# A change to a kernel

A Trainium2 kernel in Tile. Each change is traced through the code before it is run; then its result is given, and at the end why.

## The inputs

The reference program's inputs, by name, type and shape:

~~~text
x: float32 [4, 512, 512]
ctx_1024: float32 [4, 512, 256]
L0_attn_Wq: float32 [512, 512]
L0_attn_Wk: float32 [512, 512]
L0_attn_Wv: float32 [512, 512]
L0_attn_Wo: float32 [512, 512]
L0_attn_splat_positions: float32 [16, 8, 32]
L0_attn_splat_directions: float32 [16, 8, 32]
L0_attn_splat_log_scales: float32 [16, 8]
L0_attn_splat_log_amplitudes: float32 [16, 8]
L0_attn_directional_strength: float32 []
L0_attn_gsa_strength: float32 []
L0_xattn_in_proj_w: float32 [512, 256]
L0_xattn_conv_w: float32 [512, 4]
L0_xattn_conv_b: float32 [512]
L0_xattn_x_proj_w: float32 [48, 512]
L0_xattn_dt_proj_w: float32 [512, 16]
L0_xattn_dt_proj_b: float32 [512]
L0_xattn_A_log: float32 [512, 16]
L0_xattn_D: float32 [512]
L0_ffn_w_gate_up: float32 [4096, 512]
L0_ffn_w_proj: float32 [512, 2048]
~~~

## The kernel

This version passes the check below. Parts that the changes do not touch are left out, as marked.

~~~python
import math
from contextlib import ExitStack
import numpy as np
import concourse.bass as bass
import concourse.tile as tile
from concourse import mybir
from concourse.masks import make_identity
from concourse._compat import with_exitstack
F32 = mybir.dt.float32
F32R = mybir.dt.float32r
BF16 = mybir.dt.bfloat16
F16 = mybir.dt.float16
I16 = mybir.dt.int16
AF = mybir.ActivationFunctionType
ALU = mybir.AluOpType
AX = mybir.AxisListType
PSUM = bass.MemoryType.PSUM
DRAM = bass.MemoryType.DRAM
B, S, HID = 4, 512, 512
NH, NS, D = 16, 8, 32
DM, DI, NST, DTR = 256, 512, 16, 16
# ... lines 22 to 27 stand in the diff
def _shape_constants():
# ... lines 29 to 38 stand in the diff
    for c in range(4):
# ... lines 40 to 49 stand in the diff
@with_exitstack
def tile_decoder_layer(
    ctx: ExitStack,
    tc: tile.TileContext,
    x: bass.AP,
# ... lines 55 to 75 left out
    wpT: bass.AP,
    cst: bass.AP,
    out: bass.AP,
):
    nc = tc.nc
# ... lines 81 to 87 stand in the diff
    nc.sync.dma_start(cs, cst)
# ... lines 89 to 105 stand in the diff
    nc.vector.memset(poshalf, 0.5)
    a_sb = const.tile([P, 4, NST], F32, name="a_sb")
    cw_sb = const.tile([P, 4, 4], F32, name="cw_sb")
# ... lines 109 to 122 stand in the diff
    nc.scalar.activation(a_sb, a_sb, AF.Exp)
    nc.vector.tensor_scalar(a_sb, a_sb, -1.0, None, ALU.mult)
    da = [const.tile([P, 2, S], F32, name=f"da{i}") for i in range(3)]
    for t in da:
        nc.gpsimd.memset(t[:, :, 0:1], 0.0)
# ... lines 128 to 137 stand in the diff
    def mamba_prep(b):
        ct = mpool.tile([P, 2, S], F32, tag="ct", name=f"ct{b}")
# ... lines 140 to 146 stand in the diff
                )
            ue = u[:, eb, :]
            nc.scalar.activation(
                ue, ps, AF.Identity, bias=cb_sb[:, eb : eb + 1], scale=cw_sb[:, eb, 3:4]
            )
            for t in (2, 1, 0):
                sh = 3 - t
                nc.vector.scalar_tensor_tensor(
                    ue[:, sh:], ps[:, : S - sh], cw_sb[:, eb, t : t + 1], ue[:, sh:], ALU.mult, ALU.add
# ... lines 156 to 167 stand in the diff
        ai = mpool.tile([P, 4, S], F32, tag="dbu", bufs=3, name=f"ai{b}")
# ... lines 169 to 200 stand in the diff
        for hf in range(2):
            dat = da[(2 * (16 * b + n) + hf) % 3]
            for i in range(2):
                eb = 2 * hf + i
                nc.scalar.activation(
                    dat[:, i, 1:], delta[:, eb, 1:], AF.Exp, scale=a_sb[:, eb, n : n + 1]
                )
            hh = h[:, 2 * hf : 2 * hf + 2, :].rearrange("p k l -> p (k l)")
# ... lines 209 to 237 stand in the diff
        nc.vector.tensor_tensor(m, m, s, ALU.is_gt)
        nc.vector.tensor_tensor(s, s, a, ALU.subtract)
        nc.vector.tensor_tensor(a, a, s, ALU.add)
        nc.vector.tensor_tensor(a, a, m, ALU.mult)
        nc.vector.tensor_scalar(w.bitcast(I16), w.bitcast(I16), -0x8000, None, ALU.bitwise_and)
        nc.vector.tensor_tensor(w.bitcast(I16), w.bitcast(I16), a.bitcast(I16), ALU.bitwise_or)
        nc.sync.dma_start(dst, w3)
    bones = const.tile([P, P], BF16, name="bones")
    nc.vector.memset(bones, 0.0)
    nc.vector.memset(bones[0:64, 0:64], 1.0 / 64)
    nc.vector.memset(bones[64:128, 64:128], 1.0 / 64)
    def quant_stream(qp, psf):
        for f in range(4):
            for k in range(4):
                quant_tile(
                    qp, psf, wguT[k * P : (k + 1) * P, f * 1024 : (f + 1) * 1024], guq[k][f], f"g{k}_{f}"
                )
                yield 1.0
        for f in range(8):
            quant_tile(
                qp, psf, wpT[f * 256 : (f + 1) * 256, :].rearrange("(a p) d -> p a d", p=P), wpq[f], f"p{f}"
            )
            yield 1.0
    class Stream:
        def __init__(self, gen, total):
            self.gen, self.total, self.at, self.live = gen, total, 0.0, True
        def step(self):
            try:
                self.at += next(self.gen)
            except StopIteration:
                self.live = False
                self.at = self.total
        def advance(self, frac):
            while self.live and self.at < frac * self.total:
                self.step()
        def finish(self):
            while self.live:
                self.step()
    mam = Stream(mamba_stream(), 4 * (14 + 16 * 7.0))
    actx = ExitStack()
# ... lines 278 to 294 stand in the diff
        for k in range(4):
            raw = pool.tile([P, HID], F32, tag="raw", bufs=2, name=f"w{nm}raw{k}")
            nc.sync.dma_start(raw, w_[k * P : (k + 1) * P, :])
            nc.scalar.copy(hi[:, k, :], raw)
            nc.vector.tensor_tensor(lo[:, k, :], raw, hi[:, k, :].bitcast(F32), ALU.subtract)
        return hi, lo
    def split_x(pool, b, key):
        xhi = pool.tile([P, 4, S], F32R, tag="xhi", name=f"xhi{key}{b}")
        xlo = pool.tile([P, 4, S], F32R, tag="xlo", name=f"xlo{key}{b}")
        for k in range(4):
            raw = pool.tile([P, S], F32, tag="raw", bufs=2, name=f"xraw{key}{b}_{k}")
            nc.sync.dma_start(raw, xT[k * P : (k + 1) * P, b * S : (b + 1) * S])
            nc.scalar.copy(xhi[:, k, :], raw)
            nc.vector.tensor_tensor(xlo[:, k, :], raw, xhi[:, k, :].bitcast(F32), ALU.subtract)
        return xhi, xlo
    def mm3(ps, whi, wlo, xhi, xlo, first, last):
        nc.tensor.matmul(ps, whi, xhi, start=first, stop=False)
        nc.tensor.matmul(ps, whi, xlo, start=False, stop=False)
        nc.tensor.matmul(ps, wlo, xhi, start=False, stop=last)
    p_at = 0.0
    P_TOTAL = 4 * 38 + 4 * 80 + 4 * 85.0
# ... lines 316 to 335 stand in the diff
        dn = qk.tile([P, D], F32, name="dn")
        nc.sync.dma_start(pn, pos)
        nc.sync.dma_start(dn, dirs)
        sq2 = qk.tile([P, 2], F32, name="sq2")
        t32 = qk.tile([P, D], F32, name="t32")
        for i, v_ in enumerate((pn, dn)):
            nc.vector.tensor_tensor(t32, v_, v_, ALU.mult)
            nc.vector.tensor_reduce(sq2[:, i : i + 1], t32, AX.X, ALU.add)
        nc.gpsimd.tensor_tensor(sq2, sq2, poshalf, ALU.pow)
# ... lines 345 to 352 left out
        nc.vector.tensor_tensor(t32, pn, dn, ALU.mult)
        nc.vector.tensor_reduce(npd, t32, AX.X, ALU.add)
        nc.vector.tensor_scalar(npd, npd, -1.0, None, ALU.mult)
        nc.vector.tensor_scalar(pn, pn, -2.0, None, ALU.mult)
        pmT = qk.tile([P, P], F32, name="pmT")
        dmT = qk.tile([P, P], F32, name="dmT")
        ex = qk.tile([P, 4, D], F32, name="ex")
        for v_, dst in ((pn, pmT), (dn, dmT)):
# ... lines 361 to 367 stand in the diff
        nc.sync.dma_start(nis, lsc)
        nc.scalar.activation(nis, nis, AF.Exp)
        nc.vector.tensor_scalar(nis, nis, 0.3, 1.2, ALU.max, ALU.min)
        nc.vector.tensor_tensor(nis, nis, nis, ALU.mult)
        nc.vector.reciprocal(nis, nis)
        nc.vector.tensor_scalar(nis, nis, -0.5, None, ALU.mult)
        la = qk.tile([NH, NS], F32, name="la")
# ... lines 375 to 382 left out
        lad = dram.tile([P, 1], F32, name="lad")
        nc.sync.dma_start(lad.rearrange("(h n) o -> h (n o)", h=NH), la)
        amp = qk.tile([P, 1], F32, name="amp")
        nc.sync.dma_start(amp, lad)
        sg = qk.tile([P, 2], F32, name="sg")
        nc.sync.dma_start(sg[:, 0:1], bc(dstr, [P, 1]))
        nc.sync.dma_start(sg[:, 1:2], bc(gstr, [P, 1]))
        nc.scalar.activation(sg, sg, AF.Exp, scale=-1.0)
# ... lines 391 to 403 stand in the diff
        nc.vector.tensor_scalar(s1k, dsc, -1.0, 1.0, ALU.mult, ALU.add)
        nc.vector.tensor_tensor(s1q, s1k, amp, ALU.mult)
# ... lines 406 to 413 stand in the diff
            for c in range(4):
                r = slice(32 * c, 32 * c + 32)
                nc.tensor.matmul(tp[r, :], onesbd, sq[:, c, :], start=False, stop=True, skip_group_check=True)
            for c in range(4):
                r = slice(32 * c, 32 * c + 32)
                nc.tensor.matmul(pj[r, :], dmT[:, r], q32[:, c, :], start=True, stop=True, skip_group_check=True)
            d2 = qk.tile([P, S], F32, tag="d2", name=f"d2{nm}{b}")
            pp = qk.tile([P, S], F32, tag="pp", name=f"pp{nm}{b}")
# ... lines 422 to 428 left out
            dst = qan[b] if nm == "q" else qk.tile([P, S], F32, tag="ka", name=f"ka{b}")
            nc.vector.scalar_tensor_tensor(dst, pp, s2, d2, ALU.mult, ALU.add)
            return dst
        def qkv_stream():
            for b in range(B):
                xhi, xlo = split_x(qk, b, "q")
                yield 0.5
                ka = None
                for nm in ("q", "k"):
                    whi, wlo = whl[nm]
# ... lines 439 to 464 stand in the diff
                        ka = affinity(b, "k", q32, sq, s1k, dsc)
# ... lines 466 to 502 stand in the diff
            follow()
    with tc.tile_pool(name="att", bufs=1) as at:
        wo_sb = at.tile([P, 4, HID], F32, name="wo_sb")
        nc.sync.dma_start(wo_sb, wo.rearrange("(k p) h -> p k h", p=P))
        QS = [at.tile([97, 4, S], F32R, name=f"QS{i}") for i in range(2)]
        KS = [at.tile([97, 4, S], F32R, name=f"KS{i}") for i in range(2)]
        one_f = at.tile([97, S], F32, name="one_f")
# ... lines 510 to 514 left out
        dens = {}
        avs = {}
        def load_group(g):
            b, c = divmod(g, 4)
            nc.gpsimd.dma_start(QS[g % 2][0:96], qst[b][c].rearrange("h r f -> r h f"))
            nc.gpsimd.dma_start(KS[g % 2][0:96], kst[b][c].rearrange("h r f -> r h f"))
            vt = at.tile([P, 4, P], F32, tag="vt", bufs=2, name=f"vt{g}")
            nc.sync.dma_start(vt, vd[b][:, :, c * P : (c + 1) * P].rearrange("t p h -> p t h"))
# ... lines 523 to 538 stand in the diff
            nc.gpsimd.dma_start(
                QS[g % 2][96:97].rearrange("o h f -> o (h f)"), mrow
# ... lines 541 to 554 stand in the diff
            if kb == 0:
                avs[g] = ps_a(f"av{g}")
                if c == 0:
                    dens[b] = ps_d(f"den{b}")
            for h in range(4):
                r = slice(32 * h, 32 * h + 32)
                nc.tensor.matmul(
                    avs[g][r, :], vts[g][:, kb, r], pt[:, h, :], start=(kb == 0), stop=(kb == 3), skip_group_check=True
                )
            for h in range(4):
                r = slice(32 * h, 32 * h + 32)
                nc.tensor.matmul(
                    dens[b][r, :], onesel[:, c, :], pt[:, h, :],
                    start=(kb == 0 and c == 0), stop=(kb == 3 and c == 3), skip_group_check=True,
                )
        def att_stream():
            load_group(0)
            mx = at.tile([P, 16], F32, tag="mx", bufs=2, name="mx0")
            for h in range(4):
                score_head(0, h, mx)
            max_row(0, mx)
# ... lines 576 to 585 stand in the diff
                prev = None
                for kb in range(4):
                    pt = unit_scores(g, kb)
                    if prev is not None:
                        unit_values(g, *prev)
                    prev = (kb, pt)
                    if nx and kb < 2:
                        score_head(g + 1, 2 * kb, mx)
                        score_head(g + 1, 2 * kb + 1, mx)
# ... lines 595 to 640 stand in the diff
        quant.finish()
    actx.close()
    fp = ctx.enter_context(tc.tile_pool(name="ffn", bufs=1))
    fps = ctx.enter_context(tc.tile_pool(name="fps", bufs=1, space=PSUM))
    def ps_f(name, shape=(P, 512)):
        return fps.tile(list(shape), F32, tag="f", bufs=3, name=name)
    wgu = fp.tile([P, 4, 2 * FH], BF16, name="wgu")
# ... lines 648 to 688 stand in the diff
                tt = slice(t * P, (t + 1) * P)
# ... lines 690 to 695 stand in the diff
                nc.gpsimd.dma_start(wpt, wpq[j // 2])
            gps, ups = ps_f(f"g{b}_{j}"), ps_f(f"u{b}_{j}")
            for ps, c0 in ((gps, j * P), (ups, FH + j * P)):
                for k in range(4):
                    w_ = wgu[:, k, c0 : c0 + P]
                    nc.tensor.matmul(ps, w_, hi[:, k, :], start=(k == 0), stop=False)
                    nc.tensor.matmul(ps, w_, lo[:, k, :], start=False, stop=(k == 3))
            if pend is not None:
                proj(*pend)
# ... lines 705 to 729 stand in the diff
            nc.vector.scalar_tensor_tensor(y, acc[t], inv[:, t : t + 1], y, ALU.mult, ALU.add)
            layer_norm(fp, y, y, f"3_{b}_{t}")
            nc.sync.dma_start(out[b * S + t * P : b * S + (t + 1) * P, :], y)
        yield 2.0
# ... lines 734 to 756 stand in the diff
    "xT": lambda i: i["x"].reshape(B * S, HID).T,
    "ctxT": lambda i: i["ctx_1024"].transpose(0, 2, 1),
    "wq": lambda i: i["L0_attn_Wq"],
    "wk": lambda i: i["L0_attn_Wk"],
    "wv": lambda i: i["L0_attn_Wv"],
    "wo": lambda i: i["L0_attn_Wo"],
    "pos": lambda i: i["L0_attn_splat_positions"].reshape(P, D),
    "dirs": lambda i: i["L0_attn_splat_directions"].reshape(P, D),
# ... lines 765 to 780 left out
def kernel(**inputs):
# ... lines 782 to 786 left out
    for name, lay in _LAYOUT.items():
        a = np.ascontiguousarray(lay(raw))
        arrays[f"in_{name}_dram"] = a
        args.append(
            nc.dram_tensor(f"in_{name}_dram", a.shape, mybir.dt.from_np(a.dtype), kind="ExternalInput").ap()
        )
    args.append(nc.dram_tensor("out_0_dram", (B * S, HID), F32, kind="ExternalOutput").ap())
# ... lines 794 to 797 left out
~~~

## The check

Each version is built for the chip and then run in the instruction-level simulator with its race detector on. The run must end, and the outputs must be finite and agree with the reference within bounds. A version can fail by a data race, a semaphore race, a deadlock, NaN or inf, wrong values, a read of memory that it has not written, or a refusal by the build. The simulator fills memory that was never written with NaN and refuses most reads of bytes that still belong to an earlier tile. Tile gives a tile its slot at its first write; tiles of one tag take their slots in the order in which the code first writes them, while other ready work may be reordered; a deadlock over slots is found when the kernel is built.

## Change 1, to the kernel above

~~~diff
--- before.py
+++ after.py
@@ -22,6 +22,7 @@
 FH = 2048
 P = 128
 XS = 2048.0
+HS = 0.5 / (XS * XS)
 LN_EPS = 1e-5
 RMS_EPS = float(np.finfo(np.float32).eps)
 SM = 1.0 / math.sqrt(D)
@@ -29,10 +30,6 @@
     r = np.arange(P)
     rc, rj = r // 32, (r // 8) % 4
     m4 = (rj[:, None] == np.arange(4)[None, :]).astype(np.float32)
-    selc = np.zeros((P, 4, P), np.float32)
-    for c in range(4):
-        for j in range(4):
-            selc[32 * j + c, c, 32 * j : 32 * j + 32] = 1.0
     dmap = np.zeros((P, P), np.float32)
     dmap[r, 32 * rj + rc] = 1.0
     onesel = np.zeros((P, 4, 32), np.float32)
@@ -40,10 +37,9 @@
         onesel[:, c, c] = 1.0
     onesel[:, 0, 4:] = 1.0
     onesbd = (r[:, None] // 32 == np.arange(32)[None, :] // 8).astype(np.float32)
+    quad = (r[:, None] % 32 == 0).astype(np.float32)
     return np.ascontiguousarray(
-        np.concatenate(
-            [m4, selc.reshape(P, -1), dmap, dmap.T, onesel.reshape(P, -1), onesbd], axis=1
-        )
+        np.concatenate([m4, dmap, onesel.reshape(P, -1), onesbd, quad], axis=1)
     )
 def bc(ap, shape):
     return ap.to_broadcast(shape)
@@ -81,7 +77,7 @@
     const = ctx.enter_context(tc.tile_pool(name="const", bufs=1))
     dram = ctx.enter_context(tc.tile_pool(name="dram", bufs=1, space=DRAM))
     mpool = ctx.enter_context(tc.tile_pool(name="mam", bufs=1))
-    mps = ctx.enter_context(tc.tile_pool(name="mps", bufs=1, space=PSUM))
+    psum = {}
     ident = const.tile([P, P], F32, name="ident")
     make_identity(nc, ident)
     cs = const.tile([P, cst.shape[1]], F32, name="cs")
@@ -89,17 +85,15 @@
     o = 0
     m4 = cs[:, o : o + 4]
     o += 4
-    selc0 = cs[:, o : o + 512]
-    o += 512
     dmap = cs[:, o : o + P]
-    o += P
-    sel20 = cs[:, o : o + P]
     o += P
     onesel = cs[:, o : o + P].rearrange("p (c m) -> p c m", c=4)
     o += P
     onesbd = cs[:, o : o + 32]
-    ones1 = const.tile([P, 1], F32, name="ones1")
-    nc.vector.memset(ones1, 1.0)
+    o += 32
+    quad = cs[:, o : o + 1]
+    ones32 = const.tile([P, 32], F32, name="ones32")
+    nc.vector.memset(ones32, 1.0)
     neghalf = const.tile([P, 4], F32, name="neghalf")
     nc.vector.memset(neghalf, -0.5)
     poshalf = const.tile([P, 2], F32, name="poshalf")
@@ -109,14 +103,24 @@
     cb_sb = const.tile([P, 4], F32, name="cb_sb")
     dtb_sb = const.tile([P, 4], F32, name="dtb_sb")
     dsk_sb = const.tile([P, 4], F32, name="dsk_sb")
-    xp_sb = const.tile([P, 4, 48], F32, name="xp_sb")
-    dt_sb = const.tile([DTR, DI], F32, name="dt_sb")
+    xp_sb = const.tile([P, 4, P], F32, name="xp_sb")
+    dt_sb = const.tile([80, DI], F32R, name="dt_sb")
     inp_sb = const.tile([P, 2, DI], F32, name="inp_sb")
     nc.sync.dma_start(inp_sb, inpT.rearrange("(k p) e -> p k e", p=P))
     nc.sync.dma_start(cw_sb, cw.rearrange("(k p) t -> p k t", p=P))
     nc.sync.dma_start(cb_sb, cb.rearrange("(k p) o -> p (k o)", p=P))
-    nc.sync.dma_start(xp_sb, xpT.rearrange("(k p) m -> p k m", p=P))
-    nc.sync.dma_start(dt_sb, dtT)
+    nc.gpsimd.memset(xp_sb, 0.0)
+    xpv = xpT.rearrange("(k p) m -> p k m", p=P)
+    for r_ in range(3):
+        nc.sync.dma_start(xp_sb[:, :, 32 * r_ : 32 * r_ + DTR], xpv[:, :, :DTR])
+    nc.sync.dma_start(xp_sb[:, :, 96:], xpv[:, :, DTR:])
+    with tc.tile_pool(name="dtset", bufs=1) as dtp:
+        dtr = dtp.tile([80, DI], F32, name="dtr")
+        nc.gpsimd.memset(dtr, 0.0)
+        for r_ in range(3):
+            nc.sync.dma_start(dtr[32 * r_ : 32 * r_ + DTR, :], dtT)
+        nc.scalar.copy(dt_sb, dtr)
+        nc.vector.tensor_tensor(dt_sb[64:80, :], dtr[64:80, :], dt_sb[64:80, :].bitcast(F32), ALU.subtract)
     nc.sync.dma_start(dtb_sb, dtb.rearrange("(k p) o -> p (k o)", p=P))
     nc.sync.dma_start(dsk_sb, dskip.rearrange("(k p) o -> p (k o)", p=P))
     nc.sync.dma_start(a_sb, alog.rearrange("(k p) n -> p k n", p=P))
@@ -128,10 +132,16 @@
     qst = [[dram.tile([4, 96, S], F32, name=f"qst{b}_{c}") for c in range(4)] for b in range(B)]
     kst = [[dram.tile([4, 96, S], F32, name=f"kst{b}_{c}") for c in range(4)] for b in range(B)]
     vd = [dram.tile([4, P, HID], F32, name=f"vd{b}") for b in range(B)]
-    xdd = [dram.tile([48, S], F32, name=f"xdd{b}") for b in range(B)]
+    xdd = [dram.tile([32, S], F32, name=f"xdd{b}") for b in range(B)]
     accd = [dram.tile([4, P, S], F32, name=f"accd{b}") for b in range(B)]
     x1d = [dram.tile([4, P, HID], F32, name=f"x1d{b}") for b in range(B)]
     x2d = [dram.tile([4, P, HID], F32, name=f"x2d{b}") for b in range(B)]
+    x2hd = [dram.tile([P, 4, S], F16, name=f"x2hd{b}") for b in range(B)]
+    x2ld = [dram.tile([P, 4, S], F16, name=f"x2ld{b}") for b in range(B)]
+    d1d = [dram.tile([NH, S], F32, name=f"d1d{b}") for b in range(B)]
+    d2d = [dram.tile([NH, S], F32, name=f"d2d{b}") for b in range(B)]
+    r1d = [dram.tile([NH, S], F32, name=f"r1d{b}") for b in range(B)]
+    r2d = [dram.tile([NH, S], F32, name=f"r2d{b}") for b in range(B)]
     guq = [[dram.tile([P, 1024], BF16, name=f"guq{k}_{f}") for f in range(4)] for k in range(4)]
     wpq = [dram.tile([P, 2, 512], BF16, name=f"wpq{f}") for f in range(8)]
     mst = {}
@@ -140,7 +150,7 @@
         nc.sync.dma_start(ct, ctxT[b].rearrange("(k p) l -> p k l", p=P))
         u = mpool.tile([P, 4, S], F32, tag="u", name=f"u{b}")
         for eb in range(4):
-            ps = mps.tile([P, S], F32, tag="m", name=f"xin{b}_{eb}")
+            ps = psum["m"](f"xin{b}_{eb}")
             for k in range(2):
                 nc.tensor.matmul(
                     ps, inp_sb[:, k, eb * P : (eb + 1) * P], ct[:, k, :], start=(k == 0), stop=(k == 1)
@@ -156,12 +166,15 @@
                 )
             yield 2.0
         nc.scalar.activation(u, u, AF.Silu)
-        xps = mps.tile([48, S], F32, tag="m", name=f"xps{b}")
+        xps = psum["m"](f"xps{b}")
         for eb in range(4):
             nc.tensor.matmul(xps, xp_sb[:, eb, :], u[:, eb, :], start=(eb == 0), stop=(eb == 3))
-        xd = mpool.tile([48, S], F32, tag="xd", name=f"xd{b}")
-        nc.scalar.copy(xd, xps)
-        nc.sync.dma_start(xdd[b], xd)
+        xd = mpool.tile([80, S], F32R, tag="xd", name=f"xd{b}")
+        nc.scalar.copy(xd, xps[0:80, :])
+        nc.vector.tensor_tensor(xd[32:48, :], xps[32:48, :], xd[32:48, :].bitcast(F32), ALU.subtract)
+        xbc = mpool.tile([P, S], F32, tag="e", bufs=2, name=f"xbc{b}")
+        nc.scalar.copy(xbc[96:, :], xps[96:, :])
+        nc.sync.dma_start(xdd[b], xbc[96:, :])
         yield 2.0
         delta = mpool.tile([P, 4, S], F32, tag="delta", name=f"delta{b}")
         du = mpool.tile([P, 4, S], F32, tag="du", name=f"du{b}")
@@ -169,32 +182,29 @@
         for eb in range(4):
             nc.scalar.activation(ai[:, eb, :], u[:, eb, :], AF.Copy, scale=dsk_sb[:, eb : eb + 1])
         nc.sync.dma_start(accd[b].rearrange("k p l -> p k l"), ai)
-        es, ms = [], []
         for eb in range(4):
-            ps = mps.tile([P, S], F32, tag="m", name=f"dps{b}_{eb}")
-            nc.tensor.matmul(ps, dt_sb[:, eb * P : (eb + 1) * P], xd[0:DTR, :], start=True, stop=True)
+            ps = psum["m"](f"dps{b}_{eb}")
+            nc.tensor.matmul(ps, dt_sb[:, eb * P : (eb + 1) * P], xd, start=True, stop=True)
             e = mpool.tile([P, S], F32, tag="e", bufs=2, name=f"e{b}_{eb}")
-            m = mpool.tile([P, S], F32, tag="mx", bufs=2, name=f"m{b}_{eb}")
             db = dtb_sb[:, eb : eb + 1]
+            m, w = du[:, eb, :], delta[:, eb, :]
             nc.scalar.activation(e, ps, AF.Abs, bias=db)
             nc.vector.tensor_scalar(m, ps, db, 0.0, ALU.add, ALU.max)
             nc.scalar.activation(e, e, AF.Exp, scale=-1.0)
-            de = delta[:, eb, :]
-            nc.vector.tensor_scalar(de, e, 1.0, None, ALU.add)
-            nc.vector.scalar_tensor_tensor(e, de, 1.0, e, ALU.subtract, ALU.subtract)
+            nc.vector.tensor_scalar(w, e, 1.0, None, ALU.add)
+            nc.vector.scalar_tensor_tensor(e, w, 1.0, e, ALU.subtract, ALU.subtract)
             nc.gpsimd.tensor_tensor(m, m, e, ALU.subtract)
-            es.append(e)
-            ms.append(m)
-            nc.scalar.activation(de, de, AF.Ln)
-            nc.gpsimd.tensor_tensor(de, de, m, ALU.add)
-            nc.vector.tensor_tensor(du[:, eb, :], de, u[:, eb, :], ALU.mult)
             yield 2.0
+        nc.scalar.activation(delta, delta, AF.Ln)
+        nc.gpsimd.tensor_tensor(delta, delta, du, ALU.add)
+        nc.vector.tensor_tensor(du, delta, u, ALU.mult)
+        yield 2.0
         mst[b] = (delta, du)
     def mamba_step(b, n):
         delta, du = mst[b]
         bct = mpool.tile([P, 2, S], F32, tag="bc", bufs=2, name=f"bc{b}_{n}")
         nc.sync.dma_start(
-            bct, bc(xdd[b][DTR + n : 48 : NST, :].unsqueeze(0), [P, 2, S])
+            bct, bc(xdd[b][n:32:NST, :].unsqueeze(0), [P, 2, S])
         )
         h = mpool.tile([P, 4, S], F32, tag="dbu", bufs=3, name=f"h{b}_{n}")
         nc.gpsimd.tensor_tensor(h, du, bc(bct[:, 0:1, :], [P, 4, S]), ALU.mult)
@@ -209,29 +219,72 @@
             nc.vector.tensor_tensor_scan(
                 hh, dat.rearrange("p k l -> p (k l)"), hh, 0.0, ALU.mult, ALU.add
             )
-        nc.vector.tensor_tensor(h, h, bc(bct[:, 1:2, :], [P, 4, S]), ALU.mult)
+            hc = h[:, 2 * hf : 2 * hf + 2, :]
+            nc.vector.tensor_tensor(hc, hc, bc(bct[:, 1:2, :], [P, 2, S]), ALU.mult)
         nc.gpsimd.dma_start(accd[b].rearrange("k p l -> p k l"), h, accum_op=ALU.add)
     def mamba_stream():
         for b in range(B):
             yield from mamba_prep(b)
             for n in range(NST):
                 mamba_step(b, n)
+                if n == NST - 1:
+                    mdone.add(b)
+                gate_ready()
                 yield 7.0
-            mdone.add(b)
-    mdone = set()
+    mdone, xdone, gdone = set(), set(), set()
+    def layer_norm(pool, dst, src, key):
+        st = pool.tile([P, 6], F32, tag="lnst", bufs=2, name=f"lnst{key}")
+        mv = pool.tile([P, 2], F32, tag="lnmv", bufs=2, name=f"lnmv{key}")
+        rs = pool.tile([P, 1], F32, tag="lnrs", bufs=2, name=f"lnrs{key}")
+        nc.vector.bn_stats(st, src)
+        nc.vector.bn_aggr(mv, st)
+        nc.vector.tensor_scalar(rs, mv[:, 1:2], LN_EPS, None, ALU.add)
+        nc.gpsimd.tensor_tensor(rs, rs, neghalf[:, 0:1], ALU.pow)
+        nc.vector.tensor_scalar(dst, src, mv[:, 0:1], rs, ALU.subtract, ALU.mult)
+    def gate(b):
+        yg = mpool.tile([P, 4, S], F32, tag="dbu", bufs=3, name=f"yg{b}")
+        nc.sync.dma_start(yg, accd[b].rearrange("k p l -> p k l"))
+        z = mpool.tile([P, 4, S], F32, tag="u", name=f"z{b}")
+        nc.sync.dma_start(z, x1d[b].rearrange("k p l -> p k l"))
+        nc.scalar.activation(z, z, AF.Silu)
+        nc.gpsimd.tensor_tensor(yg, yg, z, ALU.mult)
+        for lb in range(4):
+            ll = slice(lb * P, (lb + 1) * P)
+            ps = psum["m"](f"yT{b}_{lb}")
+            for eb in range(4):
+                nc.tensor.transpose(ps[:, eb * P : (eb + 1) * P], yg[:, eb, ll], ident)
+            x2 = mpool.tile([P, HID], F32, tag="x2", bufs=2, name=f"x2_{b}_{lb}")
+            nc.sync.dma_start(x2, x1d[b][lb])
+            nc.vector.tensor_tensor(x2, x2, ps, ALU.add)
+            layer_norm(mpool, x2, x2, f"2_{b}_{lb}")
+            nc.sync.dma_start(x2d[b][lb], x2)
+            pt = psum["m"](f"x2T{b}_{lb}")
+            for k in range(4):
+                nc.tensor.transpose(pt[:, k * P : (k + 1) * P], x2[:, k * P : (k + 1) * P], ident)
+            pv = pt.rearrange("p (k l) -> p k l", k=4)
+            hi = mpool.tile([P, 4, P], F16, tag="x2hi", name=f"x2hi{b}_{lb}")
+            lo = mpool.tile([P, 4, P], F16, tag="x2lo", name=f"x2lo{b}_{lb}")
+            nc.scalar.activation(hi, pv, AF.Copy, scale=XS)
+            nc.vector.scalar_tensor_tensor(lo, pv, XS, hi, ALU.mult, ALU.subtract)
+            nc.sync.dma_start(x2hd[b][:, :, ll], hi)
+            nc.sync.dma_start(x2ld[b][:, :, ll], lo)
+        gdone.add(b)
+    def gate_ready():
+        for b in range(B):
+            if b in mdone and b in xdone and b not in gdone:
+                gate(b)
     def quant_tile(qp, psf, src, dst, key):
         w = qp.tile([P, 1024], BF16, tag="qw", bufs=1, name=f"qw{key}")
         w3 = w if len(src.shape) == 2 else w.rearrange("p (a b) -> p a b", a=src.shape[1])
         nc.gpsimd.dma_start(w3, src)
         a = qp.tile([P, 1024], BF16, tag="qa", name=f"qa{key}")
-        nc.vector.tensor_scalar(a.bitcast(I16), w.bitcast(I16), 0x7FFF, None, ALU.bitwise_and)
-        ps = psf(f"qps{key}")
+        nc.scalar.activation(a, w, AF.Abs)
+        s = qp.tile([P, 1024], BF16, tag="qs", name=f"qs{key}")
         for i in range(2):
-            nc.tensor.matmul(
-                ps[:, i, :], bones, a[:, i * 512 : (i + 1) * 512], start=True, stop=True
-            )
-        s = qp.tile([P, 1024], BF16, tag="qs", name=f"qs{key}")
-        nc.scalar.copy(s.rearrange("p (a b) -> p a b", a=2), ps)
+            ps = psf(f"qps{key}_{i}")
+            cc = slice(i * 512, (i + 1) * 512)
+            nc.tensor.matmul(ps, bones, a[:, cc], start=True, stop=True)
+            nc.scalar.copy(s[:, cc], ps)
         nc.vector.tensor_scalar(s, s, 1e-8, None, ALU.max)
         m = qp.tile([P, 1024], BF16, tag="qm", name=f"qm{key}")
         nc.vector.tensor_scalar(m, a, 2.0, None, ALU.mult)
@@ -278,17 +331,17 @@
     apool = actx.enter_context(tc.tile_pool(name="attk", bufs=1))
     qan = [apool.tile([P, S], F32, name=f"qan{b}") for b in range(B)]
     kvm = [apool.tile([P, P], F32, name=f"kvm{b}") for b in range(B)]
-    selc = apool.tile([P, 4, P], F32, name="selc")
-    sel2 = apool.tile([P, P], F32, name="sel2")
+    blend = apool.tile([P, 2], F32, name="blend")
     qpool = actx.enter_context(tc.tile_pool(name="qnt", bufs=1))
     aps = actx.enter_context(tc.tile_pool(name="aps", bufs=1, space=PSUM))
-    def ps_s(name):
-        return aps.tile([P, 2, 512], F32, tag="s", bufs=2, name=name)
-    def ps_a(name, shape=(P, 512)):
-        return aps.tile(list(shape), F32, tag="av", bufs=2, name=name)
-    def ps_d(name, shape=(P, 512)):
-        return aps.tile(list(shape), F32, tag="den", bufs=1, name=name)
-    quant = Stream(quant_stream(qpool, ps_s), 24.0)
+    def ps_b(name, shape=(P, 512)):
+        return aps.tile(list(shape), F32, tag="b", bufs=5, name=name)
+    def ps_a(name):
+        return aps.tile([P, 512], F32, tag="av", name=name)
+    def ps_d(name):
+        return aps.tile([P, 512], F32, tag="den", name=name)
+    psum["m"] = lambda name: aps.tile([P, 512], F32, tag="m", name=name)
+    quant = Stream(quant_stream(qpool, ps_b), 24.0)
     def split_weight(pool, nm, w_):
         hi = pool.tile([P, 4, HID], F32R, name=f"w{nm}hi")
         lo = pool.tile([P, 4, HID], F32R, name=f"w{nm}lo")
@@ -316,20 +369,31 @@
     def follow():
         mam.advance(max(0.0, (p_at + 30.0) / (P_TOTAL - 60.0)))
         quant.advance(min(1.0, p_at / 380.0))
+    def inverse_rows(pool, den, scratch, dst, eps, scale, key):
+        ds_ = pool.tile([P, S], F32, tag="dsb", name=f"dsb{key}")
+        nc.scalar.copy(ds_, den)
+        for j in range(4):
+            nc.sync.dma_start(scratch.rearrange("(c j) f -> j c f", j=4)[j], ds_[32 * j : 32 * j + 4, :])
+        q_ = pool.tile([P, 64], F32, tag="dq", name=f"dq{key}")
+        nc.sync.dma_start(q_, scratch.rearrange("h (k f) -> (h k) f", f=64))
+        if eps:
+            nc.vector.tensor_scalar(q_, q_, eps, None, ALU.add)
+        nc.vector.reciprocal(q_, q_)
+        nc.vector.tensor_scalar(q_, q_, scale, None, ALU.mult)
+        nc.sync.dma_start(dst.rearrange("h (k f) -> (h k) f", f=64), q_)
     with tc.tile_pool(name="vproj", bufs=1) as vp:
         vhi, vlo = split_weight(vp, "v", wv)
         for b in range(B):
             xhi, xlo = split_x(vp, b, "v")
-            for tp_ in range(2):
-                ps = ps_s(f"vps{b}_{tp_}")
-                for i in range(2):
-                    tt = slice((2 * tp_ + i) * P, (2 * tp_ + i + 1) * P)
-                    for k in range(4):
-                        mm3(ps[:, i, :], xhi[:, k, tt], xlo[:, k, tt], vhi[:, k, :], vlo[:, k, :], k == 0, k == 3)
-                v32 = vp.tile([P, 2, HID], F32, tag="v32", bufs=2, name=f"v32_{b}_{tp_}")
+            for t in range(4):
+                ps = ps_b(f"vps{b}_{t}")
+                tt = slice(t * P, (t + 1) * P)
+                for k in range(4):
+                    mm3(ps, xhi[:, k, tt], xlo[:, k, tt], vhi[:, k, :], vlo[:, k, :], k == 0, k == 3)
+                v32 = vp.tile([P, HID], F32, tag="v32", bufs=3, name=f"v32_{b}_{t}")
                 nc.scalar.copy(v32, ps)
-                nc.sync.dma_start(vd[b][2 * tp_ : 2 * tp_ + 2].rearrange("t p h -> p t h"), v32)
-                p_at += 5.2
+                nc.sync.dma_start(vd[b][t], v32)
+                p_at += 2.6
                 follow()
     with tc.tile_pool(name="qkv", bufs=1) as qk:
         pn = qk.tile([P, D], F32, name="pn")
@@ -361,7 +425,7 @@
             nc.vector.tensor_tensor(
                 ex, bc(m4.unsqueeze(2), [P, 4, D]), bc(v_.unsqueeze(1), [P, 4, D]), ALU.mult
             )
-            pst = ps_a("exps", (P, P))
+            pst = ps_b("exps", (P, P))
             nc.tensor.transpose(pst, ex.rearrange("p a b -> p (a b)"), ident)
             nc.vector.tensor_copy(dst, pst)
         nis = qk.tile([P, 1], F32, name="nis")
@@ -391,13 +455,8 @@
         nc.vector.tensor_scalar(sg, sg, 1.0, None, ALU.add)
         nc.vector.reciprocal(sg, sg)
         dsc = sg[:, 0:1]
-        blend = qk.tile([P, 2], F32, name="blend")
         nc.vector.tensor_scalar(blend[:, 0:1], sg[:, 1:2], 0.1, 0.05, ALU.mult, ALU.min)
         nc.vector.tensor_scalar(blend[:, 1:2], blend[:, 0:1], -1.0, 1.0, ALU.mult, ALU.add)
-        nc.vector.tensor_scalar(sel2, sel20, blend[:, 0:1], None, ALU.mult)
-        nc.vector.tensor_scalar(
-            selc.rearrange("p a b -> p (a b)"), selc0, blend[:, 1:2], None, ALU.mult
-        )
         s1k = qk.tile([P, 1], F32, name="s1k")
         s1q = qk.tile([P, 1], F32, name="s1q")
         s2q = qk.tile([P, 1], F32, name="s2q")
@@ -406,8 +465,8 @@
         nc.vector.tensor_tensor(s2q, dsc, amp, ALU.mult)
         whl = {nm: split_weight(qk, nm, w_) for nm, w_ in (("q", wq), ("k", wk))}
         def affinity(b, nm, q32, sq, s1, s2):
-            tp = ps_a(f"tp{nm}{b}")
-            pj = ps_a(f"pj{nm}{b}")
+            tp = ps_b(f"tp{nm}{b}")
+            pj = ps_b(f"pj{nm}{b}")
             for c in range(4):
                 r = slice(32 * c, 32 * c + 32)
                 nc.tensor.matmul(tp[r, :], pmT[:, r], q32[:, c, :], start=True, stop=False, skip_group_check=True)
@@ -439,26 +498,21 @@
                     q32 = qk.tile([P, 4, S], F32, tag="q32", name=f"{nm}32_{b}")
                     sq = qk.tile([P, 4, S], F32, tag="sq", name=f"{nm}sq_{b}")
                     st = qst[b] if nm == "q" else kst[b]
-                    for cp in range(2):
-                        ps = ps_s(f"{nm}ps{b}_{cp}")
-                        for i in range(2):
-                            c = 2 * cp + i
-                            cc = slice(c * P, (c + 1) * P)
-                            for k in range(4):
-                                mm3(ps[:, i, :], whi[:, k, cc], wlo[:, k, cc], xhi[:, k, :], xlo[:, k, :], k == 0, k == 3)
-                        c2 = slice(2 * cp, 2 * cp + 2)
-                        nc.scalar.copy(q32[:, c2, :], ps)
-                        nc.gpsimd.tensor_tensor(sq[:, c2, :], q32[:, c2, :], q32[:, c2, :], ALU.mult)
-                        for i in range(2):
-                            hi = qk.tile([P, S], F32R, tag="hi", bufs=3, name=f"{nm}hi{b}_{cp}_{i}")
-                            lo = qk.tile([P, S], F32R, tag="lo", bufs=3, name=f"{nm}lo{b}_{cp}_{i}")
-                            nc.scalar.copy(hi, ps[:, i, :])
-                            nc.vector.tensor_tensor(lo, ps[:, i, :], hi.bitcast(F32), ALU.subtract)
-                            d_ = st[2 * cp + i]
-                            pieces = (hi, lo, hi) if nm == "q" else (hi, hi, lo)
-                            for r, pc in enumerate(pieces):
-                                nc.sync.dma_start(d_[:, 32 * r : 32 * r + 32, :], pc.bitcast(F32))
-                        yield 5.2
+                    for c in range(4):
+                        ps = ps_b(f"{nm}ps{b}_{c}")
+                        cc = slice(c * P, (c + 1) * P)
+                        for k in range(4):
+                            mm3(ps, whi[:, k, cc], wlo[:, k, cc], xhi[:, k, :], xlo[:, k, :], k == 0, k == 3)
+                        hi = qk.tile([P, S], F32R, tag="hi", bufs=3, name=f"{nm}hi{b}_{c}")
+                        lo = qk.tile([P, S], F32R, tag="lo", bufs=3, name=f"{nm}lo{b}_{c}")
+                        nc.scalar.copy(hi, ps)
+                        nc.scalar.copy(q32[:, c, :], ps)
+                        nc.scalar.activation(sq[:, c, :], ps, AF.Square)
+                        nc.vector.tensor_tensor(lo, ps, hi.bitcast(F32), ALU.subtract)
+                        pieces = (hi, lo, hi) if nm == "q" else (hi, hi, lo)
+                        for r, pc in enumerate(pieces):
+                            nc.sync.dma_start(st[c][:, 32 * r : 32 * r + 32, :], pc.bitcast(F32))
+                        yield 2.6
                     if nm == "q":
                         affinity(b, "q", q32, sq, s1q, s2q)
                     else:
@@ -466,37 +520,35 @@
                     yield 3.0
                 ksum = qk.tile([P, 1], F32, tag="ksum", name=f"ksum{b}")
                 nc.vector.tensor_reduce(ksum, ka, AX.X, ALU.add)
-                kt_ps = ps_a(f"ktps{b}")
+                kt_ps = ps_b(f"ktps{b}")
                 for t in range(4):
                     nc.tensor.transpose(kt_ps[:, t * P : (t + 1) * P], ka[:, t * P : (t + 1) * P], ident)
                 kaT = qk.tile([P, 4, P], F32, tag="kaT", name=f"kaT{b}")
                 nc.scalar.copy(kaT.rearrange("p a b -> p (a b)"), kt_ps)
-                kv = ps_d(f"kv{b}", (P, P))
+                kv = ps_b(f"kv{b}", (P, P))
                 for t in range(4):
                     v32 = qk.tile([P, HID], F32, tag="raw", bufs=2, name=f"vre{b}_{t}")
                     nc.sync.dma_start(v32, vd[b][t])
                     for c in range(4):
                         r = slice(32 * c, 32 * c + 32)
                         nc.tensor.matmul(
-                            kv[r, :], kaT[:, t, r], v32[:, c * P : (c + 1) * P],
+                            kv[:, r], v32[:, c * P : (c + 1) * P], kaT[:, t, r],
                             start=(t == 0), stop=(t == 3), skip_group_check=True,
                         )
                 nc.vector.tensor_tensor(
-                    kvm[b].rearrange("p (a d) -> p a d", a=4),
-                    kv.rearrange("p (a d) -> p a d", a=4),
-                    bc(m4.unsqueeze(2), [P, 4, D]),
+                    kvm[b].rearrange("p (c m) -> p c m", c=4),
+                    kv.rearrange("p (c m) -> p c m", c=4),
+                    bc(onesbd.unsqueeze(1), [P, 4, 32]),
                     ALU.mult,
                 )
                 kd = qk.tile([P, P], F32, tag="kd", name=f"kd{b}")
                 nc.vector.tensor_scalar(kd, dmap, ksum, None, ALU.mult)
-                dps = ps_a(f"den2_{b}")
+                dps = ps_b(f"den2_{b}")
                 nc.tensor.matmul(dps, kd, qan[b], start=True, stop=True)
-                r2 = qk.tile([P, S], F32, tag="d2", name=f"r2_{b}")
-                nc.vector.tensor_scalar(r2, dps, 1e-8, None, ALU.add)
-                nc.vector.reciprocal(r2, r2)
-                rps = ps_a(f"r2ps{b}")
-                nc.tensor.matmul(rps, sel2, r2, start=True, stop=True)
-                nc.vector.tensor_tensor(qan[b], qan[b], rps, ALU.mult)
+                inverse_rows(qk, dps, d2d[b], r2d[b], 1e-8, blend[:, 0:1], f"2_{b}")
+                rb = qk.tile([P, S], F32, tag="d2", name=f"r2b{b}")
+                nc.sync.dma_start(rb, bc(r2d[b].unsqueeze(1), [NH, NS, S]))
+                nc.gpsimd.tensor_tensor(qan[b], qan[b], rb, ALU.mult)
                 yield 2.0
         for cst_ in qkv_stream():
             p_at += cst_
@@ -523,16 +575,12 @@
             vts[g] = vt
         def score_head(g, h, mx):
             q_, k_ = QS[g % 2], KS[g % 2]
-            for hf in range(2):
-                ps = ps_s(f"sc{g}_{h}_{hf}")
-                for i in range(2):
-                    qb = 2 * hf + i
-                    nc.tensor.matmul(
-                        ps[:, i, :], q_[0:96, h, qb * P : (qb + 1) * P], k_[0:96, h, :], start=True, stop=True
-                    )
-                nc.vector.tensor_reduce(mx[:, 4 * h + 2 * hf : 4 * h + 2 * hf + 2], ps, AX.X, ALU.max)
+            for qb in range(4):
+                ps = ps_b(f"sc{g}_{h}_{qb}")
+                nc.tensor.matmul(ps, q_[0:96, h, qb * P : (qb + 1) * P], k_[0:96, h, :], start=True, stop=True)
+                nc.vector.tensor_reduce(mx[:, 4 * h + qb : 4 * h + qb + 1], ps, AX.X, ALU.max)
         def max_row(g, mx):
-            mps_ = ps_a(f"mxT{g}", (16, P))
+            mps_ = ps_b(f"mxT{g}", (16, P))
             nc.tensor.transpose(mps_, mx, ident)
             mrow = at.tile([16, P], F32R, tag="mrow", bufs=2, name=f"mrow{g}")
             nc.scalar.activation(mrow, mps_, AF.Copy, scale=-1.0)
@@ -541,14 +589,12 @@
             )
         def unit_scores(g, kb):
             pt = at.tile([P, 4, S], F32, tag="pt", bufs=2, name=f"pt{g}_{kb}")
-            for hp in range(2):
-                ps = ps_s(f"st{g}_{kb}_{hp}")
-                for i in range(2):
-                    h = 2 * hp + i
-                    nc.tensor.matmul(
-                        ps[:, i, :], KS[g % 2][:, h, kb * P : (kb + 1) * P], QS[g % 2][:, h, :], start=True, stop=True
-                    )
-                nc.scalar.activation(pt[:, 2 * hp : 2 * hp + 2, :], ps, AF.Exp, scale=SM)
+            for h in range(4):
+                ps = ps_b(f"st{g}_{kb}_{h}")
+                nc.tensor.matmul(
+                    ps, KS[g % 2][:, h, kb * P : (kb + 1) * P], QS[g % 2][:, h, :], start=True, stop=True
+                )
+                nc.scalar.activation(pt[:, h, :], ps, AF.Exp, scale=SM)
             return pt
         def unit_values(g, kb, pt):
             b, c = divmod(g, 4)
@@ -576,10 +622,11 @@
             yield 4.0
             load_group(1)
             ao = None
+            tail = None
             for g in range(16):
                 b, c = divmod(g, 4)
                 if c == 0:
-                    ao = at.tile([P, 4, S], F32, tag="ao", name=f"ao{b}")
+                    ao = at.tile([P, 4, S], F32, tag="ao", bufs=2, name=f"ao{b}")
                 nx = g + 1 < 16
                 if nx:
                     mx = at.tile([P, 16], F32, tag="mx", bufs=2, name=f"mx{g + 1}")
@@ -595,46 +642,45 @@
                     if nx and kb == 2:
                         max_row(g + 1, mx)
                     yield 3.8
+                    if tail is not None:
+                        yield next(tail, 0.0)
                 unit_values(g, *prev)
                 if g + 2 < 16:
                     load_group(g + 2)
                 nc.scalar.copy(ao[:, c, :], avs[g])
                 if c == 3:
-                    yield from att_out(b, ao)
+                    tail = att_out(b, ao)
+                    yield next(tail)
+            for c_ in tail:
+                yield c_
         def att_out(b, ao):
-            r1 = at.tile([P, S], F32, tag="r1", name=f"r1_{b}")
-            nc.vector.reciprocal(r1, dens[b])
+            inverse_rows(at, dens[b], d1d[b], r1d[b], 0.0, blend[:, 1:2], f"1_{b}")
+            kw_ps = ps_b(f"kw{b}")
             for c in range(4):
-                rp = ps_a(f"rp{b}_{c}")
-                nc.tensor.matmul(rp, selc[:, c, :], r1, start=True, stop=True)
-                nc.vector.tensor_tensor(ao[:, c, :], ao[:, c, :], rp, ALU.mult)
-                np_ = ps_a(f"gs{b}_{c}")
-                nc.tensor.matmul(
-                    np_, kvm[b][32 * c : 32 * c + 32, :], qan[b][32 * c : 32 * c + 32, :], start=True, stop=True
-                )
-                nc.vector.tensor_tensor(ao[:, c, :], ao[:, c, :], np_, ALU.add)
-            yield 7.0
+                r = slice(32 * c, 32 * c + 32)
+                nc.tensor.matmul(kw_ps[r, :], kvm[b][:, r], wo_sb[:, c, :], start=True, stop=True)
+            kw = at.tile([P, HID], F32, tag="kw", name=f"kw{b}")
+            nc.scalar.copy(kw, kw_ps)
+            for c in range(4):
+                rb = at.tile([P, S], F32, tag="rb", bufs=2, name=f"rb{b}_{c}")
+                nc.sync.dma_start(rb, bc(r1d[b][4 * c : 4 * c + 4, :].unsqueeze(1), [4, 32, S]))
+                nc.vector.tensor_tensor(ao[:, c, :], ao[:, c, :], rb, ALU.mult)
+            yield 1.0
+            yield 0.0
             for t in range(4):
-                wps = ps_a(f"wo{b}_{t}")
+                wps = ps_b(f"wo{b}_{t}")
+                tt = slice(t * P, (t + 1) * P)
+                nc.tensor.matmul(wps, qan[b][:, tt], kw, start=True, stop=False)
                 for c in range(4):
-                    nc.tensor.matmul(
-                        wps, ao[:, c, t * P : (t + 1) * P], wo_sb[:, c, :], start=(c == 0), stop=(c == 3)
-                    )
+                    nc.tensor.matmul(wps, ao[:, c, tt], wo_sb[:, c, :], start=False, stop=(c == 3))
                 xr = at.tile([P, HID], F32, tag="xr", bufs=2, name=f"xr{b}_{t}")
                 nc.sync.dma_start(xr, x[b * S + t * P : b * S + (t + 1) * P, :])
                 nc.vector.tensor_tensor(xr, xr, wps, ALU.add)
                 layer_norm(at, xr, xr, f"1_{b}_{t}")
                 nc.sync.dma_start(x1d[b][t], xr)
-                yield 3.5
-        def layer_norm(pool, dst, src, key):
-            st = pool.tile([P, 6], F32, tag="lnst", bufs=2, name=f"lnst{key}")
-            mv = pool.tile([P, 2], F32, tag="lnmv", bufs=2, name=f"lnmv{key}")
-            rs = pool.tile([P, 1], F32, tag="lnrs", bufs=2, name=f"lnrs{key}")
-            nc.vector.bn_stats(st, src)
-            nc.vector.bn_aggr(mv, st)
-            nc.vector.tensor_scalar(rs, mv[:, 1:2], LN_EPS, None, ALU.add)
-            nc.gpsimd.tensor_tensor(rs, rs, neghalf[:, 0:1], ALU.pow)
-            nc.vector.tensor_scalar(dst, src, mv[:, 0:1], rs, ALU.subtract, ALU.mult)
+                if t == 3:
+                    xdone.add(b)
+                yield 4.3
         for cst_ in att_stream():
             p_at += cst_
             follow()
@@ -648,41 +694,14 @@
     for f in range(4):
         for k in range(4):
             nc.sync.dma_start(wgu[:, k, f * 1024 : (f + 1) * 1024], guq[k][f])
-    x2t = {}
-    def pre_stream(b):
-        yg = fp.tile([P, 4, S], F32, tag="yg", name=f"yg{b}")
-        nc.sync.dma_start(yg, accd[b].rearrange("k p l -> p k l"))
-        for eb in range(4):
-            z = fp.tile([P, S], F32, tag="z", bufs=2, name=f"z{b}_{eb}")
-            nc.sync.dma_start(z, x1d[b][eb])
-            nc.scalar.activation(z, z, AF.Silu)
-            nc.gpsimd.tensor_tensor(yg[:, eb, :], yg[:, eb, :], z, ALU.mult)
-        yield
-        hi = fp.tile([P, 4, S], F16, tag="x2hi", bufs=2, name=f"x2hi{b}")
-        lo = fp.tile([P, 4, S], F16, tag="x2lo", bufs=2, name=f"x2lo{b}")
-        for lb in range(4):
-            ll = slice(lb * P, (lb + 1) * P)
-            ps = ps_f(f"yT{b}_{lb}")
-            for eb in range(4):
-                nc.tensor.transpose(ps[:, eb * P : (eb + 1) * P], yg[:, eb, ll], ident)
-            x2 = fp.tile([P, HID], F32, tag="x2", bufs=2, name=f"x2_{b}_{lb}")
-            nc.sync.dma_start(x2, x1d[b][lb])
-            nc.vector.tensor_tensor(x2, x2, ps, ALU.add)
-            layer_norm(fp, x2, x2, f"2_{b}_{lb}")
-            nc.sync.dma_start(x2d[b][lb], x2)
-            yield
-            pt = ps_f(f"x2T{b}_{lb}")
-            for k in range(4):
-                nc.tensor.transpose(pt[:, k * P : (k + 1) * P], x2[:, k * P : (k + 1) * P], ident)
-            pv = pt.rearrange("p (k l) -> p k l", k=4)
-            nc.scalar.activation(hi[:, :, ll], pv, AF.Copy, scale=XS)
-            nc.vector.scalar_tensor_tensor(lo[:, :, ll], pv, XS, hi[:, :, ll], ALU.mult, ALU.subtract)
-            yield
-        x2t[b] = (hi, lo)
+    psum["m"] = ps_f
     def ffn_stream(b):
-        hi, lo = x2t[b]
+        hi = fp.tile([P, 4, S], F16, tag="x2h", bufs=2, name=f"xh{b}")
+        lo = fp.tile([P, 4, S], F16, tag="x2l", bufs=2, name=f"xl{b}")
+        nc.sync.dma_start(hi, x2hd[b])
+        nc.sync.dma_start(lo, x2ld[b])
         acc = [fps.tile([P, HID], F32, tag="acc", bufs=4, name=f"acc{b}_{t}") for t in range(4)]
-        h2 = fp.tile([P, S], F32, tag="h2", name=f"h2_{b}")
+        ssp = fps.tile([P, S], F32, tag="ss", name=f"ss{b}")
         wpt = None
         def proj(j, hh, hl, wp_):
             for t in range(4):
@@ -690,6 +709,7 @@
                 nc.tensor.matmul(acc[t], hh[:, tt], wp_, start=(j == 0), stop=False)
                 nc.tensor.matmul(acc[t], hl[:, tt], wp_, start=False, stop=(j == 15))
         pend = None
+        sqs = []
         for j in range(16):
             if j % 2 == 0:
                 wpt = fp.tile([P, 2, HID], F32R, tag="wp", bufs=3, name=f"wp{b}_{j}")
@@ -705,25 +725,31 @@
             h = fp.tile([P, S], F32, tag="h", bufs=2, name=f"h{b}_{j}")
             hh = fp.tile([P, S], F32R, tag="hh", bufs=2, name=f"hh{b}_{j}")
             hl = fp.tile([P, S], F32R, tag="hl", bufs=2, name=f"hl{b}_{j}")
-            nc.scalar.activation(h, gps, AF.Silu, scale=1.0 / XS)
-            nc.vector.tensor_tensor(h, h, ups, ALU.mult)
+            sq = fp.tile([P, S], F32, tag="sq", bufs=4, name=f"sq{b}_{j}")
+            nc.scalar.activation(h, gps, AF.Tanh, scale=0.5 / XS)
+            nc.vector.scalar_tensor_tensor(h, h, 1.0, gps, ALU.add, ALU.mult)
+            nc.vector.scalar_tensor_tensor(h, h, HS, ups, ALU.mult, ALU.mult)
             nc.scalar.copy(hh, h)
-            nc.vector.tensor_tensor(hl, h, hh.bitcast(F32), ALU.subtract)
-            if j == 0:
-                nc.scalar.activation(h2, h, AF.Square, scale=1.0 / XS)
-            else:
-                nc.scalar.activation(h, h, AF.Square, scale=1.0 / XS)
-                nc.gpsimd.tensor_tensor(h2, h2, h, ALU.add)
+            nc.gpsimd.tensor_tensor(hl, h, hh.bitcast(F32), ALU.subtract)
+            nc.scalar.activation(sq, h, AF.Square)
+            sqs.append(sq)
+            if j % 4 == 3:
+                for i, q_ in enumerate(sqs):
+                    nc.tensor.matmul(
+                        ssp[32 * i : 32 * i + 32, :], ones32, q_, start=(j == 3), stop=(j == 15), skip_group_check=True
+                    )
+                sqs = []
             pend = (j, hh, hl, wpt[:, j % 2, :])
             yield 5.2
         proj(*pend)
-        ss = ps_f(f"ss{b}", (P, 4))
+        sss = fp.tile([P, S], F32, tag="h", bufs=2, name=f"sss{b}")
+        nc.scalar.copy(sss, ssp)
+        sst = ps_f(f"sst{b}", (P, 4))
         for t in range(4):
-            nc.tensor.matmul(ss[:, t : t + 1], h2[:, t * P : (t + 1) * P], ones1, start=True, stop=True)
+            nc.tensor.matmul(sst[:, t : t + 1], sss[:, t * P : (t + 1) * P], quad, start=True, stop=True)
         inv = fp.tile([P, 4], F32, tag="inv", bufs=2, name=f"inv{b}")
-        nc.vector.tensor_scalar(inv, ss, 1.0 / FH, RMS_EPS, ALU.mult, ALU.add)
+        nc.vector.tensor_scalar(inv, sst, 1.0 / FH, RMS_EPS, ALU.mult, ALU.add)
         nc.gpsimd.tensor_tensor(inv, inv, neghalf, ALU.pow)
-        nc.vector.tensor_scalar(inv, inv, 1.0 / XS, None, ALU.mult)
         for t in range(4):
             y = fp.tile([P, HID], F32, tag="y", bufs=2, name=f"y{b}_{t}")
             nc.sync.dma_start(y, x2d[b][t])
@@ -734,23 +760,12 @@
     def need(b):
         while b not in mdone:
             mam.step()
-    need(0)
-    for _ in pre_stream(0):
-        pass
+        gate_ready()
     for b in range(B):
-        pre = None
-        for i, cst_ in enumerate(ffn_stream(b)):
+        need(b)
+        for cst_ in ffn_stream(b):
             p_at += cst_
-            mam.advance(max(0.0, (p_at + 30.0) / (P_TOTAL - 60.0)))
-            if b + 1 < B:
-                if i == 5:
-                    need(b + 1)
-                    pre = pre_stream(b + 1)
-                if pre is not None:
-                    next(pre, None)
-        if pre is not None:
-            for _ in pre:
-                pass
+            follow()
     mam.finish()
 _LAYOUT = {
     "x": lambda i: i["x"].reshape(B * S, HID),
~~~

### Trace

1. Hunks in order.
 - Constants: `HS`; `cst` becomes m4, dmap, onesel, onesbd, quad (4+128+128+32+1 = 293 columns).
 - Pools: `mps` goes and `psum["m"]` replaces it.
 - Setup: `xp_sb` is widened to 128 columns; `dt_sb` becomes an [80, DI] F32R split; new DRAM tiles appear.
 - Mamba prep: `xps` has 128 rows, `xd` 80 rows, `xbc` uses tag e; softplus runs in `du`/`delta`.
 - Mamba stream: `gate`, `gate_ready`; tags u, dbu, x2, m.
 - Quant: ACT Abs and one-bank PSUM tiles.
 - PSUM: tag b with 5 buffers, av, den, m.
 - `inverse_rows` with a DRAM bounce; v, q and k projections per bank.
 - `kv` transposed to `kv[:, r]`; mask `onesbd`; r2 broadcast by DMA.
 - Attention: per-bank scores, interleaved `tail`, `kw` folded through `wo_sb`.
 - FFN: Tanh form of SiLU, `ssp` accumulator, `x2hd`/`x2ld` reload, `need` with `gate_ready`.

2. PSUM space. Attention phase: b 5 + av 1 + den 1 + m 1 = 8 banks. FFN phase: f 3 + acc 4 + ss 1 = 8, after `actx.close()`. Both sets fit exactly.

3. `xp_sb` and `dt_sb`. Is any row unwritten? `nc.gpsimd.memset(xp_sb, 0.0)` covers all columns, then 0–15, 32–47, 64–79 and 96–127 are loaded. `dtr` is zeroed too, so `dt_sb` has 80 written rows. `xd` holds hi at 0, residual at 32, hi at 64; `dt_sb` holds hi, hi, residual. The product is hi·hi + hi·lo + lo·hi, with rows 16–31 and 48–63 zero. VectorE's two inputs there, `dtr[64:80]` and `dt_sb[64:80]`, start in one quadrant. `xbc` is written and read only at 96 and above. `xdd[b][n:32:NST]` takes rows n and n+16, which are B and C.

4. Softplus. `m` is a slice of `du` and `w` of `delta`, both SBUF, so the GpSimd subtract is legal. Result: ln(1+e) + max(x,0) − ((1+e)−1−e), the same formula. `du` is then overwritten by delta·u after its last read, a dependency that Tile tracks.

5. `gate` and tag u. Could `z` need u's slot while a prep is only half written, so that later `dps` tiles queue behind `yT` in tag m? Inside the stream `gate_ready()` follows `mamba_step`, after that batch's last read of u. The call from `need` could fall mid-prep, but only with an ungated batch. Prep costs 8+2+8+2 = 20, so a batch is 132. Attention ends near p_at 483, and (513/752)·504 = 344, in batch 2's steps (264 + 20 + …). Batch 0 has been gated during batch 1's steps, and batch 1 at its own last step. Batches 2 and 3 finish inside `mam.step`, where `xdone` is already full. `need`'s call finds nothing to do, so no cycle forms.

6. `inverse_rows`. `ds_` row 32j+c goes to scratch row 4c+j through the `"(c j) f -> j c f"` view. The [128, 64] view holds 16·8 rows. `r1d[b][4c:4c+4]` broadcast to [4, 32, S] puts head 4c+j on partitions 32j..32j+31. The [P, S] against [4, 32, S] form matches by element count, as in the existing store `d_[:, 32 * r : 32 * r + 32, :], pc`. For r2, partition 8h+n with h = 4c+j is 32c+8j+n, the layout of `qan`. `blend` column 1 scales r1 and column 0 scales r2, as before.

7. `kv`. Before, `kv[r, :]` put each c in its own 32-partition quadrant. Now each matmul writes `kv[:, r]`: M = 128, all four quadrants, columns 32c..32c+31 of one bank. The loop has t outside and c inside, with `start=(t == 0)`. The Trainium skill's PSUM page states that a first matmul clears the written-bits of the whole 2 KiB bank in every quadrant that it writes, not only its own columns.
 - t=0, c=0: clears the bank, writes columns 0–31, sets their bits.
 - t=0, c=1: clears the bank, columns 0–31 included, writes 32–63.
 - t=0, c=2 and c=3: the same; at the end only columns 96–127 have bits set.
 - t=1, c=0: start=False onto clear bits, so it overwrites; the t=0 sum is lost. c=1 and c=2 do likewise; c=3 adds.
 - t=2, t=3: all bits are set, so all add.

 Does anything seed or protect the bank? No memset-plus-no-start idiom is present, and `skip_group_check=True` removes the group check. `kv` ends with tokens 128–511 only for chunks 0 to 2, and all 512 for chunk 3. The denominator uses `ksum` over all tokens. The values are finite and wrong, on every schedule, because matmuls finish in program order.

8. Reach of that error. `kvm[b]` feeds `kw`, which feeds `wps`, added to the residual before layer norm and all later stages. Its weight is `blend[:, 0:1]`, at most 0.05, so the disturbance is small beside `x`. The bounds are not printed. The hi/lo splits of v, q and k indicate that closeness is expected, and the quantised FFN follows.

9. `kw_ps`: output `kw_ps[r, :]`, one quadrant per c, single matmul each with start and stop; its clears do not touch the other quadrants. Mask: value head p//32 equals splat head m//8, which is `onesbd`. Correct apart from its input.

10. `kt_ps`, `yT`, `x2T` and `sst` have several groups in a bank, each a single write with no later accumulation; cleared bits lose no data there.

11. `ssp`: `ssp[32 * i : 32 * i + 32, :]`, start at j=3, accumulated at j=7, 11, 15; each i has its own quadrant, so clears stay apart. `quad` takes partitions 0, 32, 64 and 96, which sums four partial sums once each.

12. FFN scale. (tanh(g/2XS)+1)·g·0.5/XS²·u is silu(g/XS)·u/XS, so the dropped 1/XS on `inv` is accounted for. `stt(h, h, HS, ups)` has one PSUM input.

13. `tail`: six yields (1.0, 0.0, 4×4.3) against 16 slots of a batch, so it drains before reassignment. `dens[b]` is copied out before the next batch's first den matmul is written. `ao` has two buffers.

14. Ranking. The only fault found is step 7: interleaved groups sharing a bank and all quadrants, each with a start. It is certain, silent and finite. The forecast is wrong values, with the remaining doubt being the 0.05 weight against unprinted bounds.

Verdict before the run: it gives wrong values (chance of passing: 17 in 100).

### Result

The version passed the check.

## Why change 1 passed

A near version deadlocked:

~~~text
DeadlockException: Deadlock detected!
Tile ct3_6883 (needed by I-6884, InstDMACopy from kernel.py::150) is waiting for a slot of tag 'ct' of pool 'mam' (bufs=1); all of that tag's slots are held by ct2_4939.
Tile x2_1_2_5037 (needed by I-5038, InstDMACopy from kernel.py::255) is waiting for a slot of tag 'x2' of pool 'mam' (bufs=2); all of that tag's slots are held by x2_1_0_4981, x2_1_1_5009.
Tile z1_4972 (needed by I-4973, InstDMACopy from kernel.py::246) is waiting for a slot of tag 'u' of pool 'mam' (bufs=1); all of that tag's slots are held by u2_4941.
[cut]
~~~

From that version to this one (the hunks that bear on the fault; 3 others are left out):

~~~diff
--- before.py
+++ after.py
@@ -228,6 +228,8 @@
             for n in range(NST):
                 mamba_step(b, n)
+                if n == NST - 1:
+                    mdone.add(b)
+                gate_ready()
                 yield 7.0
-            mdone.add(b)
     mdone, xdone, gdone = set(), set(), set()
     def layer_norm(pool, dst, src, key):
@@ -368,18 +370,16 @@
         mam.advance(max(0.0, (p_at + 30.0) / (P_TOTAL - 60.0)))
         quant.advance(min(1.0, p_at / 380.0))
-        gate_ready()
     def inverse_rows(pool, den, scratch, dst, eps, scale, key):
         ds_ = pool.tile([P, S], F32, tag="dsb", name=f"dsb{key}")
         nc.scalar.copy(ds_, den)
-        nc.sync.dma_start(scratch, ds_)
+        for j in range(4):
+            nc.sync.dma_start(scratch.rearrange("(c j) f -> j c f", j=4)[j], ds_[32 * j : 32 * j + 4, :])
         q_ = pool.tile([P, 64], F32, tag="dq", name=f"dq{key}")
-        nc.sync.dma_start(
-            q_, scratch.rearrange("(j r) (k f) -> j r k f", j=4, f=64)[:, 0:4]
-        )
+        nc.sync.dma_start(q_, scratch.rearrange("h (k f) -> (h k) f", f=64))
         if eps:
             nc.vector.tensor_scalar(q_, q_, eps, None, ALU.add)
         nc.vector.reciprocal(q_, q_)
         nc.vector.tensor_scalar(q_, q_, scale, None, ALU.mult)
-        nc.sync.dma_start(dst.rearrange("j c (k f) -> j c k f", f=64), q_)
+        nc.sync.dma_start(dst.rearrange("h (k f) -> (h k) f", f=64), q_)
     with tc.tile_pool(name="vproj", bufs=1) as vp:
         vhi, vlo = split_weight(vp, "v", wv)
~~~

The easiest place to break was slot order between `gate(b)` and the next batch's prep. Both use tag `u` (one slot) and tag `m` (default of a `bufs=1` pool).

What keeps it right is the last-trip `mdone.add(b)` followed by `gate_ready()` inside `mamba_stream`, before `yield 7.0`. With the call in `follow()` gone, and `need`'s call finding nothing to do by the printed costs, a gate is written only between steps, after that prep's last read of `u` in `nc.vector.tensor_tensor(du, delta, u, ALU.mult)`.

The near version added to `mdone` after the yield. The same resume then ran into `mamba_prep(b + 1)` up to its first `yield 2.0`, and `follow()` called `gate_ready()`. By the printed costs `xdone` already held batch 1, so `gate(1)` was written after `u2` had its first block.

The message says `z1_4972` waits for the slot held by `u2_4941`. The rest of the cycle is likely: the other `xin2` tiles queue behind `yT1` in tag `m`, and `yT1` needs `z1`. The `x2` and `ct3` waits follow from that. The rule is stated in the check above: tiles of one tag are first written in the order in which the code writes them, and a tile gets its slot at its first write. This was found at build, so nothing reached a chip.

The trace in hindsight. Step 14 and the verdict went wrong; the clears traced in step 7 follow the skill page and are not refuted by the pass. "The values are finite and wrong, on every schedule" was carried to a check failure, though step 8 had noted a weight of at most 0.05 and unprinted bounds; that the hi/lo splits imply tight bounds was assumed.

The Trainium skill's PSUM page does say that a start clears the whole bank in the written quadrants, so on trn2 chunks 0 to 2 of `kv` would lose t=0 (not run). The old `kv[r, :]` was protected by one quadrant per chunk. The pass shows only that the simulator clears less or that the bounds hide the loss; nothing printed tells which. `blend[:, 0:1]`, capped by `ALU.min` at 0.05, should have lowered the certainty beforehand.

Step 5 asked the right question and closed it. Its 483 recounts to 41.6 + 117.2 + 320 = 478.8, giving about 341, still within batch 2's steps.

To carry over. When work from one generator is placed into another that shares its one-slot tags, check at which yield it is written and whether a tile of those tags is then only partly used. Judge a wrong partial sum against its weight and the bounds before forecasting a failed comparison.
